# A change to a kernel

A Trainium2 kernel in raw Bass. Each change is traced through the code before it is run; then its result is given, and at the end why.

## The inputs

From the reference program:

~~~python
kernel_name = 'mk_cond_seq_d2_seqx_r8_a44a9b'
~~~

The reference program's inputs, by name, type and shape:

~~~text
x: float32 [16, 128, 128]
cond_1024: float32 [16, 128]
mask_BxS_bk1: bool [16, 128]
L0_cond_norm1_w: float32 [128]
L0_cond_film1_w: float32 [128, 256]
L0_cond_film1_b: float32 [256]
L0_cond_q_w: float32 [128, 128]
L0_cond_q_b: float32 [128]
L0_cond_k_w: float32 [128, 128]
L0_cond_k_b: float32 [128]
L0_cond_v_w: float32 [128, 128]
L0_cond_v_b: float32 [128]
L0_cond_proj_w: float32 [128, 128]
L0_cond_proj_b: float32 [128]
L0_cond_norm2_w: float32 [128]
L0_cond_film2_w: float32 [128, 256]
L0_cond_film2_b: float32 [256]
L0_cond_mlp_w1: float32 [128, 512]
L0_cond_mlp_b1: float32 [512]
L0_cond_mlp_w2: float32 [512, 128]
L0_cond_mlp_b2: float32 [128]
L1_cond_qkv_w: float32 [384, 128]
L1_cond_qkv_b: float32 [384]
L1_cond_proj_w: float32 [128, 128]
L1_cond_proj_b: float32 [128]
L1_cond_fc1_w: float32 [512, 128]
L1_cond_fc1_b: float32 [512]
L1_cond_fc2_w: float32 [128, 512]
L1_cond_fc2_b: float32 [128]
L1_cond_ada_w: float32 [768, 128]
L1_cond_ada_b: float32 [768]
~~~

## The kernel

This version passes the check below. Parts that the changes do not touch are left out, as marked.

~~~python
from contextlib import ExitStack
import concourse.bass as bass
from concourse import mybir
F32 = mybir.dt.float32
F32R = mybir.dt.float32r
BF16 = mybir.dt.bfloat16
I32 = mybir.dt.int32
ALU = mybir.AluOpType
ACT = mybir.ActivationFunctionType
AX = mybir.AxisListType
B, N, C = 16, 128, 128
H, HD = 16, 8
F = 4 * C
FC = F // C
G = 4
EPS = 1e-6
MASKED = -1e9
MASK_ROW, MAX_ROW = HD, HD + 1
SCORE_ROWS, SHIFT_ROWS = HD + 1, HD + 2
_W = [("cond", B), ("film1", 2 * C), ("film2", 2 * C), ("cols0", 16), ("q", C), ("k", C), ("vt", C),
      ("proj", C), ("x_end", 0), ("mlp1", F), ("mlp2", F), ("m_end", 0), ("ada", 6 * C),
      ("cols1", 16), ("q1", C), ("k1", C), ("v1", C), ("proj1", C), ("fc1", F), ("fc2", F)]
# ... lines 23 to 26 left out
W_ALL = _n
_R = [("proj_b", C), ("mlp_b2", C), ("proj1_b", C), ("fc2_b", C), ("gate_b", 2 * C)]
# ... lines 29 to 32 left out
R_ALL = _n
def build(nc, x, weights, rows, mask, gates, out):
    with ExitStack() as ctx:
        def sb(name, shape, dt=F32):
            return ctx.enter_context(nc.sbuf_tensor(name, shape, dt))
        def sem(name):
            return ctx.enter_context(nc.semaphore(name))
        W = sb("W", [128, W_ALL])
        R = sb("R", [128, R_ALL])
# ... lines 42 to 51 left out
        half = sb("half", [N, B])
        ident = sb("ident", [128, 128])
        xn = [sb(f"xn{u}", [N, G, C]) for u in range(2)]
        hT = [sb(f"hT{u}", [C, G, N]) for u in range(2)]
# ... lines 56 to 73 left out
        gate = sb("gate", [N, B, 2, C])
        pbias1 = sb("pbias1", [N, C])
        bcol1 = sb("bcol1", [C, N])
        gtmp = sb("gtmp", [N, G, C])
        mask_i = sb("mask_i", [128, B, N], I32)
        mask_b = sb("mask_b", [128, B, N], BF16)
        mask_ri = sb("mask_ri", [B, N], I32)
        aug = sb("aug", [B, 3, N])
        spare = sb("spare", [N, 1])
        xc = [sb(f"xc{u}", [N, C]) for u in range(2)]
        hc = [sb(f"hc{u}", [C, N]) for u in range(2)]
        q_sb = [sb(f"q_sb{u}", [128, N]) for u in range(2)]
        k_sb = [sb(f"k_sb{u}", [128, N]) for u in range(2)]
        q_pad = sb("q_pad", [128, B, 4, N])
        k_pad = sb("k_pad", [128, B, 4, N])
        vx = [sb(f"vx{u}", [N, 8 * 64]) for u in range(4)]
        nm = [sb(f"nm{u}", [N, 16]) for u in range(2)]
        nmT = [sb(f"nmT{u}", [16, N]) for u in range(2)]
        pT = [shared[:, 4 * u:4 * u + 4] for u in range(2)]
        oT = [sb(f"oT{u}", [128, 2, N]) for u in range(2)]
        rden = [sb(f"rden{u}", [N, 16]) for u in range(2)]
        on = [sb(f"on{u}", [N, 16, HD]) for u in range(2)]
        onT = [sb(f"onT{u}", [C, N]) for u in range(2)]
        attn = [sb(f"attn{u}", [N, C]) for u in range(2)]
        gated = [sb(f"gated{u}", [N, C]) for u in range(2)]
        ps = ctx.enter_context(nc.psum_tensor("ps", [128, 8, 512], F32))
        def bank(i):
            return ps[:, i, :].rearrange("p (g n) -> p g n", g=G)
        def w(name, size=C, at=0):
            a = W_AT[name] + at
            return W[:, a:a + size]
        def row(name, size=C, at=0):
            a = R_AT[name] + at
            return R[:, a:a + size]
        def col(name, j):
            return w(name, 1, j)
        COL = {"q_b": 0, "k_b": 1, "v_b": 2, "n1": 3, "n2": 4, "film1": 5, "film2": 7, "mlp_b1": 9}
        COL1 = {"ada": 0, "v_b": 6, "fc1": 7, "q_b": 11, "k_b": 12}
        names = """x_in0 x_in1 x_in2 x_in3 w_film w_attn0 w_ada w_mlp0 w_block1 rows_in mask_in mask_rin gate_out gate_in y_out
            ident_ok half_ok spare_ok stats_ok film_mm film_one film_ok silu_e silu_one silu_ok
            ada_mm ada_ok gate_ok bias_mm wvp_mm wvp_ok bias_ok bcol_ok pbias_ok aug_ok aug_in maskb_ok c_vinit
            a_pow a_xn a_xb a_T a_h a_Q a_K a_V a_qT a_kT a_v a_S a_max a_exp a_PT a_pT a_PV a_rden a_res
            b_pow b_xn b_xb b_T b_h b_M1 b_gelu b_M2 b_res
            c_pow c_xb c_gp c_xc c_Tx c_h c_Q c_KV c_q c_k c_v c_qs0 c_qs1 c_ks0 c_ks1
            c_S c_max c_NT c_nm c_nms0 c_nms1 c_T c_exp c_PV c_oT c_T2 c_rden c_on c_T3 c_onT c_pr c_at c_ga c_res c_st
            d_pow d_xn d_xb d_T d_h d_M1 d_gelu d_M2 d_gm d_gp d_res""".split()
        s = {n: sem(n) for n in names}
        PER_GROUP = 2 * G + 2
        def stats_end(k, g):
            return PER_GROUP * (G * k + g + 1)
        UP = (2, 3, 0, 1)
        block = ctx.enter_context(nc.Block())
        @block.sync
        def _(sp):
            sp.dma_start(xs[:, 0:G], x[:, 0:G]).then_inc(s["x_in0"], 16)
            for n, (a, b) in enumerate((("q", "x_end"), ("ada", "q1"), ("mlp1", "m_end"), ("q1", None))):
                a, b = W_AT[a], W_AT[b] if b else W_ALL
                sp.dma_start(W[:, a:b], weights[:, a:b]).then_inc(s[("w_attn0", "w_ada", "w_mlp0", "w_block1")[n]], 16)
                if n == 0:
                    for g in range(1, 4):
                        sp.dma_start(xs[:, G * g:G * g + G], x[:, G * g:G * g + G]).then_inc(s[f"x_in{g}"], 16)
            sp.wait_ge(s["aug_ok"], 3)
            for k, (to, at) in enumerate(((q_pad, MASK_ROW), (k_pad, MASK_ROW), (k_pad, MAX_ROW))):
                for r in range(4):
                    p = 32 * r + at
                    sp.dma_start(to[p:p + 1], aug[:, k, :].unsqueeze(1).broadcast_to((B, 4, N))).then_inc(s["aug_in"], 16)
            sp.wait_ge(s["gate_ok"], 1)
            sp.dma_start(gates, gate_rows[:].rearrange("b g c -> b (g c)")).then_inc(s["gate_out"], 16)
            sp.wait_ge(s["gate_out"], 16)
            sp.dma_start(gate[:], gates.rearrange("b f -> (b f)").partition_broadcast(128)).then_inc(s["gate_in"], 16)
            def spread(to, of, b, signal):
                for r in range(4):
                    sp.dma_start(to[32 * r:32 * r + HD, b], of[b % 2][32 * r:32 * r + 32]).then_inc(s[signal + "01"[b % 2]], 16)
            def front_k(b):
                sp.wait_ge(s["c_k"], b + 1)
                spread(k_pad, k_sb, b, "c_ks")
            def front_q(b):
                sp.wait_ge(s["c_q"], b + 1)
                spread(q_pad, q_sb, b, "c_qs")
            def shift(b):
                sp.wait_ge(s["c_nm"], b + 1)
                sp.dma_start(q_pad[MAX_ROW:128:32, b], nmT[b % 2][:]).then_inc(s["c_nms" + "01"[b % 2]], 16)
            front_q(0)
# ... lines 157 to 167 left out
            sp.wait_ge(s["y_out"], 5 * 16)
        @block.tensor
        def _(pe):
            mm = nc.tensor.matmul
            def transposes(dst, src, signal):
                for j in range(G):
                    ins = nc.tensor.transpose(dst[:, j], src[:, j], ident[:])
                ins.then_inc(signal, 1)
            def a_norm(g):
                pe.wait_ge(s["a_xn"], g + 1)
                transposes(bank(0), xn[g % 2], s["a_T"])
            def a_qk(g, n):
                if n == 0:
                    pe.wait_ge(s["a_h"], g + 1)
                mm(ps[:, 1 + n, :], w("qk"[n]), hT[g % 2][:], start=True, stop=True).then_inc(s[("a_Q", "a_K")[n]], 1)
            def a_value(g):
                pe.wait_ge(s["wvp_ok"], 1)
                for j in range(G):
                    ins = mm(bank(3)[:, j], hT[g % 2][:, j], wvp[:], start=True, stop=True, skip_group_check=True)
                ins.then_inc(s["a_V"], 1)
            def a_scores(g):
                u = g % 2
                pe.wait_ge(s["a_qT"], g + 1)
                pe.wait_ge(s["a_kT"], g + 1)
                for j in range(G):
                    ins = mm(bank(4 + 3 * u)[:, j], qT[u][:, j], kT[u][:, j], start=True, stop=True, skip_group_check=True)
                ins.then_inc(s["a_S"], 1)
                pe.wait_ge(s["a_v"], g + 1)
            def a_turn(g):
                pe.wait_ge(s["a_exp"], G * (g + 1))
                transposes(bank(5), p0[g % 2], s["a_PT"])
            def a_weighted(g):
                pe.wait_ge(s["a_pT"], g + 1)
                if g:
                    pe.wait_ge(s["a_res"], G * g)
                for j in range(G):
                    ins = mm(bank(6)[:, j], pT0[g % 2][:, j], v0[g % 2][:, j], start=True, stop=True, skip_group_check=True)
                ins.then_inc(s["a_PV"], 1)
            def m_norm(p, g, t_bank):
                pe.wait_ge(s[p + "xn"], g + 1)
                if g:
                    pe.wait_ge(s[p + "h"], g)
                transposes(bank(t_bank), xn[g % 2], s[p + "T"])
            def m_up(p, g, w1, h_bank, chunks=range(FC), some=slice(None)):
                for f in chunks[some]:
                    if f == chunks[0]:
                        pe.wait_ge(s[p + "h"], g + 1)
                    if g:
                        pe.wait_ge(s[p + "gelu"], FC * (g - 1) + chunks.index(f) + 1)
                    mm(ps[:, h_bank + f, :], w(w1, C, C * f), hT[g % 2][:], start=True, stop=True).then_inc(s[p + "M1"], 1)
            def m_down(p, g, w2, o_bank, js=range(G)):
                pe.wait_ge(s[p + "gelu"], FC * (g + 1))
                if p == "b_" and g:
                    pe.wait_ge(s["b_res"], g)
                if p == "d_" and g > 1:
                    pe.wait_ge(s["d_gm"], g - 1)
                for j in js:
                    for f in range(FC):
                        ins = mm(bank(o_bank)[:, j], hid[g % 2][:, f, j], w(w2, C, C * f),
                                 start=(f == 0), stop=(f == FC - 1), skip_group_check=True)
                    if j == G - 1 or (p == "d_" and j == G // 2 - 1):
                        ins.then_inc(s[p + "M2"], 1)
            def turn_x(b):
                pe.wait_ge(s["c_xc"], b + 1)
                if b:
                    pe.wait_ge(s["c_h"], b)
                if b > 1:
                    pe.wait_ge(s["c_k"], b - 1)
                    pe.wait_ge(s["c_v"], b - 1)
                nc.tensor.transpose(ps[:, 6, 0:N], xc[b % 2][:], ident[:]).then_inc(s["c_Tx"], 1)
            def project(b):
                u = b % 2
                pe.wait_ge(s["c_h"], b + 1)
                if b:
                    pe.wait_ge(s["c_q"], b)
                mm(ps[:, 7, 2 * N:3 * N], w("q1"), hc[u][:], start=True, stop=True).then_inc(s["c_Q"], 1)
                if b:
                    pe.wait_ge(s["c_k"], b)
                    pe.wait_ge(s["c_v"], b)
                mm(ps[:, 6, N:2 * N], w("k1"), hc[u][:], start=True, stop=True)
                mm(ps[:, 6, 2 * N:2 * N + C], hc[u][:], w("v1"), start=True, stop=True).then_inc(s["c_KV"], 1)
            def scores(b):
                pe.wait_ge(s["c_qs" + "01"[b % 2]], 64 * (b // 2 + 1))
                pe.wait_ge(s["c_ks" + "01"[b % 2]], 64 * (b // 2 + 1))
                if b:
                    pe.wait_ge(s["c_max"], 2 * b)
                if b > 1:
                    pe.wait_ge(s["c_exp"], 2 * (b - 2) + 1)
                for t in range(4):
                    for r in range(4):
                        some = slice(32 * r, 32 * r + SCORE_ROWS)
                        ins = mm(bank(r)[:, t], q_pad[some, b, t], k_pad[some, b, t], start=True, stop=True,
                                 skip_group_check=True)
                ins.then_inc(s["c_S"], 1)
            def scores_t(b):
                pe.wait_ge(s["c_nms" + "01"[b % 2]], 16 * (b // 2 + 1))
                if b + 1 < B:
                    pe.wait_ge(s["c_max"], 2 * (b + 1) + 1)
                else:
                    pe.wait_ge(s["c_exp"], 2 * (b - 1) + 1)
                if b == 0:
                    pe.wait_ge(s["b_res"], 4)
                else:
                    pe.wait_ge(s["c_oT"], b)
                if b > 1:
                    pe.wait_ge(s["c_onT"], b - 1)
                for t in range(4):
                    for r in range(4):
                        some = slice(32 * r, 32 * r + SHIFT_ROWS)
                        ins = mm(bank((0, 1, 4, 5)[r])[:, t], k_pad[some, b, t], q_pad[some, b, t], start=True, stop=True,
                                 skip_group_check=True)
                ins.then_inc(s["c_T"], 1)
            def turn_maxima(b):
                pe.wait_ge(s["c_max"], 2 * b + 2)
                nc.tensor.transpose(ps[0:16, 7, 3 * N:4 * N], nm[b % 2][:], ident[:]).then_inc(s["c_NT"], 1)
            def weighted(b):
                pe.wait_ge(s["c_exp"], 2 * b + 2)
                pe.wait_ge(s["c_v"], b + 1)
                v = vx[b % 4][:].rearrange("n (e j s c) -> n e j s c", e=2, j=4, s=2)
                p = pT[b % 2].rearrange("n (e s) j q -> n e j s q", e=2)
                for e in range(2):
                    for s2 in range(2):
                        for j in range(4):
                            ins = mm(ps[32 * j:32 * j + 32, 5, N * e:N * e + N], v[:, e, j, s2], p[:, e, j, s2],
                                     start=(s2 == 0), stop=(s2 == 1), skip_group_check=True)
                ins.then_inc(s["c_PV"], 1)
            def back_a(b):
                pe.wait_ge(s["c_oT"], b + 1)
                if b:
                    pe.wait_ge(s["c_at"], b)
                for e in range(2):
                    ins = nc.tensor.transpose(ps[:, 7, 128 * e:128 * e + 128], oT[b % 2][:, e], ident[:])
                ins.then_inc(s["c_T2"], 1)
            def back_b(b):
                pe.wait_ge(s["c_on"], b + 1)
                pe.wait_ge(s["c_exp"], min(2 * (b + 1) + 2, 2 * B))
                nc.tensor.transpose(ps[:, 4, 0:N], on[b % 2][:].rearrange("n h d -> n (h d)"), ident[:]).then_inc(s["c_T3"], 1)
            def back_c(b):
                pe.wait_ge(s["c_onT"], b + 1)
                pe.wait_ge(s["c_q"], min(b + 5, B))
                mm(ps[:, 7, 3 * N:3 * N + C], onT[b % 2][:], w("proj1"), start=True, stop=True).then_inc(s["c_pr"], 1)
            def step(b):
                if b < B:
                    scores(b)
                if 0 <= b - 3 < B:
                    back_b(b - 3)
                if 0 <= b - 2 < B:
                    weighted(b - 2)
                if 0 <= b - 3 < B:
                    back_c(b - 3)
                if b == B:
                    m_up("d_", 0, "fc1", 0, UP, slice(0, 2))
                if 0 <= b - 1 < B:
                    scores_t(b - 1)
                if 0 <= b - 2 < B:
                    back_a(b - 2)
                if b + 2 < B:
                    project(b + 2)
                if b + 3 < B:
                    turn_x(b + 3)
                if b < B:
                    turn_maxima(b)
            pe.wait_ge(s["w_film"], 16)
            for j in range(4):
                ins = mm(ps[:, 7, B * j:B * j + B], w(("film1", "film2")[j // 2], C, C * (j % 2)), w("cond", B),
                         start=(j == 0), stop=True, skip_group_check=True)
            ins.then_inc(s["film_mm"], 1)
            pe.wait_ge(s["ident_ok"], 2)
            a_norm(0)
            pe.wait_ge(s["w_attn0"], 16)
            mm(ps[:, 6, 0:C], w("vt"), w("proj"), start=True, stop=True).then_inc(s["wvp_mm"], 1)
            pe.wait_ge(s["bcol_ok"], 1)
            mm(ps[:, 5, 0:C], bcol[:], w("proj"), start=True, stop=True).then_inc(s["wvp_mm"], 1)
            a_qk(0, 0)
            a_norm(1)
# ... lines 343 to 365 left out
            for n, j in enumerate((1, 4, 0, 3)):
                ins = mm(ps[:, 7, B * n:B * n + B], w("ada", C, C * j), silu[:], start=(n == 0), stop=True,
                         skip_group_check=True)
            for n, j in enumerate((2, 5)):
                ins = mm(ps[0:B, 7, C * n + C:C * n + 2 * C], silu[:], w("ada", C, C * j), start=False, stop=True,
                         skip_group_check=True)
            ins.then_inc(s["ada_mm"], 1)
            m_up("b_", 1, "mlp1", 0)
            pe.wait_ge(s["a_res"], B)
            pe.wait_ge(s["w_block1"], 16)
            pe.wait_ge(s["bcol_ok"], 2)
            mm(ps[:, 6, 0:C], bcol1[:], w("proj1"), start=True, stop=True).then_inc(s["bias_mm"], 1)
            m_norm("b_", 2, 4)
            m_down("b_", 0, "mlp2", 5)
            m_up("b_", 2, "mlp1", 0)
            m_norm("b_", 3, 4)
            m_down("b_", 1, "mlp2", 5)
            pe.wait_ge(s["pbias_ok"], 1)
            turn_x(0)
            m_up("b_", 3, "mlp1", 0)
            pe.wait_ge(s["gate_ok"], 1)
            project(0)
            turn_x(1)
            m_down("b_", 2, "mlp2", 5)
            project(1)
            turn_x(2)
            m_down("b_", 3, "mlp2", 5)
            pe.wait_ge(s["c_vinit"], 8)
            pe.wait_ge(s["aug_in"], 12 * 16)
            pe.wait_ge(s["b_gelu"], FC * 4)
            for b in range(B):
                step(b)
            pe.wait_ge(s["c_v"], B)
            m_norm("d_", 0, 6)
            pe.wait_ge(s["c_max"], 2 * B)
            step(B)
            m_norm("d_", 1, 6)
            pe.wait_ge(s["c_exp"], 2 * B - 1)
            m_up("d_", 0, "fc1", 0, UP, slice(2, 4))
            step(B + 1)
            m_up("d_", 1, "fc1", 0, UP, slice(0, 2))
            step(B + 2)
            m_up("d_", 1, "fc1", 0, UP, slice(2, 4))
            m_norm("d_", 2, 6)
            pe.wait_ge(s["c_at"], B)
            m_down("d_", 0, "fc2", 7)
            m_up("d_", 2, "fc1", 0, UP)
# ... lines 413 to 419 left out
        def _(act):
            a = nc.scalar.activation
            act.dma_start(W[:, 0:W_AT["q"]], weights[:, 0:W_AT["q"]]).then_inc(s["w_film"], 16)
            act.dma_start(R[:, :], rows.partition_broadcast(128)).then_inc(s["rows_in"], 16)
            act.dma_start(mask_i[:], mask.rearrange("b n -> (b n)").partition_broadcast(128)).then_inc(s["mask_in"], 16)
            act.dma_start(mask_ri[:], mask).then_inc(s["mask_rin"], 16)
            act.wait_ge(s["w_film"], 16)
            a(cond_e[:], w("cond", B), ACT.Exp, scale=-1.0).then_inc(s["silu_e"], 1)
            def affine(p, g, k, src):
                act.wait_ge(s[p + "T"], g + 1)
                for j in range(G):
                    b = G * g + j
                    ins = a(hT[g % 2][:, j], src[:, j], ACT.Identity, bias=shift[:, k, b:b + 1],
                            scale=scale[:, k, b:b + 1])
                ins.then_inc(s[p + "h"], 1)
            def a_kv(g):
                act.wait_ge(s["a_K"], g + 1)
                a(kT[g % 2][:], bank(2), ACT.Identity, bias=col("cols0", COL["k_b"])).then_inc(s["a_kT"], 1)
                act.wait_ge(s["a_V"], g + 1)
                a(v0[g % 2][:], bank(3), ACT.Copy).then_inc(s["a_v"], 1)
            def a_exp(g):
                u = g % 2
                act.wait_ge(s["a_max"], g + 1)
                for j in range(G):
                    a(p0[u][:, j], bank(4 + 3 * u)[:, j], ACT.Exp, bias=amax[:, u, j:j + 1],
                      accum_out=aden[:, u, j:j + 1]).then_inc(s["a_exp"], 1)
            act.wait_ge(s["film_ok"], 2)
            affine("a_", 0, 0, bank(0))
            act.wait_ge(s["wvp_mm"], 1)
            a(wvp[:], ps[:, 6, 0:C], ACT.Copy).then_inc(s["wvp_ok"], 1)
            affine("a_", 1, 0, bank(0))
            a_kv(0)
# ... lines 452 to 459 left out
            def gelus(p, g, func, bcols, bat, h_bank, chunks=range(FC), some=slice(None)):
                for f in chunks[some]:
                    act.wait_ge(s[p + "M1"], FC * g + chunks.index(f) + 1)
                    if g > 1:
                        act.wait_ge(s[p + "M2"], (g - 1) * (2 if p == "d_" else 1))
                    a(hid[g % 2][:, f], bank(h_bank + f), func, bias=col(bcols, bat + f)).then_inc(s[p + "gelu"], 1)
            gelus("b_", 0, ACT.Gelu, "cols0", COL["mlp_b1"], 0)
            affine("b_", 1, 1, bank(4))
            gelus("b_", 1, ACT.Gelu, "cols0", COL["mlp_b1"], 0)
            affine("b_", 2, 1, bank(4))
            gelus("b_", 2, ACT.Gelu, "cols0", COL["mlp_b1"], 0)
            affine("b_", 3, 1, bank(4))
            def front_h(b):
                act.wait_ge(s["c_Tx"], b + 1)
                act.wait_ge(s["ada_ok"], 1)
                a(hc[b % 2][:], ps[:, 6, 0:N], ACT.Identity, bias=shift[:, 2, b:b + 1], scale=scale[:, 2, b:b + 1])\
                    .then_inc(s["c_h"], 1)
            def front_k(b):
                act.wait_ge(s["c_KV"], b + 1)
                a(k_sb[b % 2][:], ps[:, 6, N:2 * N], ACT.Identity, bias=col("cols1", COL1["k_b"])).then_inc(s["c_k"], 1)
            def front_v(b):
                v = ps[:, 6, 2 * N:2 * N + C].rearrange("n (a k d) -> n a k d", k=2, d=HD)
                slots = vx[b % 4][:].rearrange("n (a z) -> n a z", z=64)
                for k in range(2):
                    ins = a(slots[:, :, 48 * k:48 * k + HD], v[:, :, k], ACT.Copy)
                ins.then_inc(s["c_v"], 1)
            def weights_of(b, e):
                act.wait_ge(s["c_T"], b + 1)
                a(pT[b % 2][:, 2 * e:2 * e + 2], ps[:, 4 * e:4 * e + 2, :].rearrange("n r (t q) -> n r t q", t=4),
                  ACT.Exp, scale=HD ** -0.5).then_inc(s["c_exp"], 1)
            def turned_o(b):
                act.wait_ge(s["c_T3"], b + 1)
                a(onT[b % 2][:], ps[:, 4, 0:N], ACT.Copy).then_inc(s["c_onT"], 1)
            def back_o(b):
                act.wait_ge(s["c_PV"], b + 1)
                a(oT[b % 2][:], ps[:, 5, 0:2 * N].rearrange("p (e n) -> p e n", e=2), ACT.Copy).then_inc(s["c_oT"], 1)
            def projected(b):
                act.wait_ge(s["c_pr"], b + 1)
                if b > 1:
                    act.wait_ge(s["c_ga"], b - 1)
                a(attn[b % 2][:], ps[:, 7, 3 * N:3 * N + C], ACT.Copy).then_inc(s["c_at"], 1)
            def step(b):
                if 0 <= b - 2 < B - 1:
                    weights_of(b - 2, 1)
                if b + 2 < B:
                    front_h(b + 2)
                if 0 <= b - 3 < B:
                    turned_o(b - 3)
                if b + 1 < B:
                    front_k(b + 1)
                if 0 <= b - 2 < B:
                    back_o(b - 2)
                if b + 1 < B:
                    front_v(b + 1)
                if 0 <= b - 3 < B:
                    projected(b - 3)
                if 0 <= b - 1 < B:
                    weights_of(b - 1, 0)
            gelu = ACT.Gelu_apprx_tanh
            def d_gelus(g, some=slice(None)):
                gelus("d_", g, gelu, "cols1", COL1["fc1"], 0, UP, some)
            front_h(0)
            gelus("b_", 3, ACT.Gelu, "cols0", COL["mlp_b1"], 0)
            act.wait_ge(s["c_vinit"], 4)
            front_h(1)
            front_k(0)
            front_v(0)
            act.wait_ge(s["spare_ok"], 1)
            a(spare[:], spare[:], ACT.Exp)
            for b in range(B):
                step(b)
            affine("d_", 0, 3, bank(6))
            step(B)
            weights_of(B - 1, 1)
            affine("d_", 1, 3, bank(6))
            d_gelus(0, slice(0, 1))
            step(B + 1)
            d_gelus(0, slice(1, 2))
            step(B + 2)
# ... lines 539 to 545 left out
        def _(dve):
# ... lines 547 to 549 left out
            def statistics(k, g):
# ... lines 551 to 561 left out
                if k < 2:
                    v.tensor_tensor(mean_sq[:], agg[:, :, 0], agg[:, :, 0], ALU.mult).then_inc(ok, 1)
                    dve.wait_ge(ok, base + 2 * G + 1)
                    v.scalar_tensor_tensor(out=ve, in0=agg[:, :, 1], scalar=EPS, in1=mean_sq[:], op0=ALU.add, op1=ALU.add)\
# ... lines 566 to 569 left out
            def d_norm(g):
                dve.wait_ge(s["d_pow"], g + 1)
                if g > 1:
                    dve.wait_ge(s["d_T"], g - 1)
                for j in range(G):
                    b = G * g + j
                    ins = v.tensor_scalar(xn[g % 2][:, j], xs[:, b], mean[:, 1, b:b + 1], rstd[:, 3, b:b + 1],
                                          ALU.subtract, ALU.mult)
                ins.then_inc(s["d_xn"], 1)
            dve.wait_ge(s["x_in0"], 16)
# ... lines 580 to 587 left out
            for k, n in enumerate(("n1", "n2")):
                v.tensor_scalar(scale[:, k, :], scale[:, k, :], col("cols0", COL[n]), None, ALU.mult)\
                    .then_inc(s["film_ok"], 1)
            dve.wait_ge(s["x_in1"], 16)
# ... lines 592 to 597 left out
            def a_q(g):
                dve.wait_ge(s["a_Q"], g + 1)
                v.tensor_scalar(qT[g % 2][:], bank(1), col("cols0", COL["q_b"]), C ** -0.5, ALU.add, ALU.mult)\
                    .then_inc(s["a_qT"], 1)
            def a_max(g):
                u = g % 2
                dve.wait_ge(s["a_S"], g + 1)
                v.tensor_reduce(amax[:, u, :], bank(4 + 3 * u), AX.X, ALU.max, negate=True).then_inc(s["a_max"], 1)
            def a_turn(g):
                dve.wait_ge(s["a_PT"], g + 1)
                v.tensor_copy(pT0[g % 2][:], bank(5)).then_inc(s["a_pT"], 1)
            def a_residual(g):
                u = g % 2
                dve.wait_ge(s["a_exp"], G * (g + 1))
                v.reciprocal(arden[:, u, :], aden[:, u, :]).then_inc(s["a_rden"], 1)
                dve.wait_ge(s["a_rden"], g + 1)
                dve.wait_ge(s["a_xb"], g + 1)
                dve.wait_ge(s["a_PV"], g + 1)
                for j in range(G):
                    b = G * g + j
                    v.scalar_tensor_tensor(out=xs[:, b], in0=bank(6)[:, j], scalar=arden[:, u, j:j + 1], in1=xb[:, b],
                                           op0=ALU.mult, op1=ALU.add).then_inc(s["a_res"], 1)
            a_q(0)
            dve.wait_ge(s["x_in3"], 16)
            statistics(0, 3)
            a_max(0)
            for g in range(4):
# ... lines 625 to 635 left out
                if g == 0:
                    dve.wait_ge(s["silu_e"], 1)
                    v.tensor_scalar(cond_s[:], cond_e[:], 1.0, None, ALU.add).then_inc(s["silu_one"], 1)
                    dve.wait_ge(s["silu_one"], 1)
                    v.reciprocal(cond_r[:], cond_s[:]).then_inc(s["silu_one"], 1)
                    dve.wait_ge(s["silu_one"], 2)
                    v.tensor_tensor(silu[:], w("cond", B), cond_r[:], ALU.mult).then_inc(s["silu_ok"], 1)
            statistics(1, 3)
            def b_residual(g):
                b = G * g
                dve.wait_ge(s["b_M2"], g + 1)
                dve.wait_ge(s["b_xb"], g + 1)
                v.tensor_tensor(xs[:, b:b + G], bank(5), xb[:, b:b + G], ALU.add).then_inc(s["b_res"], 1)
                dve.wait_ge(s["b_res"], g + 1)
                statistics(2, g)
            def d_residual(g, j, n):
                b = G * g + j
                dve.wait_ge(s["d_M2"], 2 * g + (j + n) // 2)
                rows = slice(j, j + n)
                o = bank(6 if n < G and j else (7, 5)[g % 2])[:, rows]
                v.tensor_tensor(gmul[g % 2][:, rows], o, gate[:, b:b + n, 1, :], ALU.mult).then_inc(s["d_gm"], 1)
                dve.wait_ge(s["d_gm"], g + 1 + j // 2)
                dve.wait_ge(s["d_xb"], g + 1)
                v.tensor_tensor(xs[:, b:b + n], gmul[g % 2][:, rows], xb[:, b:b + n], ALU.add).then_inc(s["d_res"], 1)
# ... lines 660 to 670 left out
            def front_q(b):
                dve.wait_ge(s["c_Q"], b + 1)
                dve.wait_ge(s["maskb_ok"], 1)
                v.scalar_tensor_tensor(out=q_sb[b % 2][:], in0=ps[:, 7, 2 * N:3 * N], scalar=col("cols1", COL1["q_b"]),
                                       in1=mask_b[:, b], op0=ALU.add, op1=ALU.mult).then_inc(s["c_q"], 1)
            def maxima(b):
                dve.wait_ge(s["c_S"], b + 1)
                for e in range(2):
                    v.tensor_reduce(nm[b % 2][:, 8 * e:8 * e + 8],
                                    ps[:, 2 * e:2 * e + 2, :].rearrange("n r (t k) -> n (r t) k", t=4), AX.X, ALU.max,
                                    negate=True).then_inc(s["c_max"], 1)
            def turned_max(b):
                dve.wait_ge(s["c_NT"], b + 1)
                v.tensor_copy(nmT[b % 2][:], ps[0:16, 7, 3 * N:4 * N]).then_inc(s["c_nm"], 1)
            def normalise(b):
                o = ps[:, 7, 0:256].rearrange("n (h z) -> n h z", z=16)
                dve.wait_ge(s["c_T2"], b + 1)
                v.reciprocal(rden[b % 2][:], o[:, :, HD]).then_inc(s["c_rden"], 1)
                dve.wait_ge(s["c_rden"], b + 1)
                v.tensor_tensor(on[b % 2][:], o[:, :, 0:HD], rden[b % 2][:].unsqueeze(2).broadcast_to((N, 16, HD)), ALU.mult)\
                    .then_inc(s["c_on"], 1)
            def next_statistics(b):
                dve.wait_ge(s["c_res"], b + 1)
                v.bn_stats(bn_c[:], xs[:, b]).then_inc(s["c_st"], 1)
                dve.wait_ge(s["c_st"], 4 * b + 1)
                v.bn_aggr(agg_c[:], bn_c[:]).then_inc(s["c_st"], 1)
                dve.wait_ge(s["c_st"], 4 * b + 2)
                v.tensor_scalar(var_eps[:, 3, b:b + 1], agg_c[:, 1:2], EPS, None, ALU.add).then_inc(s["c_st"], 1)
                v.tensor_copy(mean[:, 1, b:b + 1], agg_c[:, 0:1]).then_inc(s["c_st"], 1)
            def step(b):
                if b < B:
                    maxima(b)
                    turned_max(b)
                if 0 <= b - 2 < B:
                    normalise(b - 2)
                if b + 2 < B:
                    front_q(b + 2)
                if 0 <= b - 4 < B:
                    next_statistics(b - 4)
# ... lines 710 to 730 left out
        def _(pool):
            p = nc.gpsimd
            p.memset(ident[:], 0.0).then_inc(s["ident_ok"], 1)
            pool.wait_ge(s["ident_ok"], 1)
            p.affine_select(out=ident[:], in_=ident[:], compare_op=ALU.not_equal, fill=1.0, base=0,
                            pattern=[[-1, 128]], channel_multiplier=1).then_inc(s["ident_ok"], 1)
            p.memset(aug[:, 2, :], 1.0).then_inc(s["aug_ok"], 1)
            def root(k, g, signal):
                if k < 3:
                    pool.wait_ge(s["stats_ok"], stats_end(k, g))
                else:
                    pool.wait_ge(s["c_st"], 4 * G * (g + 1))
                pool.wait_ge(s["half_ok"], 1)
                p.tensor_tensor(rstd[:, k, G * g:G * g + G], var_eps[:, k, G * g:G * g + G], half[:, 0:G], ALU.pow)\
                    .then_inc(signal, 1)
            def bias_add(g, bias, signal):
                b = G * g
                p.tensor_tensor(xb[:, b:b + G], xs[:, b:b + G], bias.unsqueeze(1).broadcast_to((N, G, C)), ALU.add)\
                    .then_inc(signal, 1)
            def norm(k, g, p_):
                root(k, g, s[p_ + "pow"])
                pool.wait_ge(s[p_ + "pow"], g + 1)
                if g > 1:
                    pool.wait_ge(s[p_ + "T"], g - 1)
                elif k == 1:
                    pool.wait_ge(s["a_T"], g + 3)
                for j in range(G):
                    b = G * g + j
                    ins = p.tensor_scalar(xn[g % 2][:, j], xs[:, b], rstd[:, k, b:b + 1], 0.0, ALU.mult, ALU.add)
                ins.then_inc(s[p_ + "xn"], 1)
            norm(0, 0, "a_")
            pool.wait_ge(s["ident_ok"], 2)
            pool.wait_ge(s["w_film"], 16)
            p.tensor_scalar(bcol[:], ident[:], 0.0, col("cols0", COL["v_b"]), ALU.mult, ALU.add).then_inc(s["bcol_ok"], 1)
            norm(0, 1, "a_")
            pool.wait_ge(s["bias_ok"], 1)
            bias_add(0, bias_a[:], s["a_xb"])
            norm(0, 2, "a_")
            bias_add(1, bias_a[:], s["a_xb"])
            norm(0, 3, "a_")
            bias_add(2, bias_a[:], s["a_xb"])
            bias_add(3, bias_a[:], s["a_xb"])
            for u in range(4):
                p.memset(vx[u][:], 0.0).then_inc(s["c_vinit"], 1)
            pool.wait_ge(s["c_vinit"], 4)
            for t in vx:
                for k in range(2):
                    z = t[:].rearrange("n (a z) -> n a z", z=64)[:, :, 48 * k + HD:48 * k + HD + 1]
                    ins = p.memset(z, 1.0)
                ins.then_inc(s["c_vinit"], 1)
            def next_bias(g):
                pool.wait_ge(s["a_res"], G * (g + 1))
                bias_add(g, row("mlp_b2"), s["b_xb"])
            pool.wait_ge(s["rows_in"], 16)
            norm(1, 0, "b_")
            next_bias(0)
            pool.wait_ge(s["w_ada"], 16)
            p.tensor_scalar(bcol1[:], ident[:], 0.0, col("cols1", COL1["v_b"]), ALU.mult, ALU.add).then_inc(s["bcol_ok"], 1)
            pool.wait_ge(s["mask_rin"], 16)
            p.tensor_scalar(aug[:, 0, :], mask_ri[:], 1.0, 0.0, ALU.mult, ALU.add).then_inc(s["aug_ok"], 1)
            p.tensor_scalar(aug[:, 1, :], mask_ri[:], -MASKED, MASKED, ALU.mult, ALU.add).then_inc(s["aug_ok"], 1)
            norm(1, 1, "b_")
            next_bias(1)
            pool.wait_ge(s["mask_in"], 16)
            p.tensor_scalar(mask_b[:].rearrange("p b n -> p (b n)"), mask_i[:].rearrange("p b n -> p (b n)"), 1.0, 0.0,
                            ALU.mult, ALU.add).then_inc(s["maskb_ok"], 1)
            norm(1, 2, "b_")
            next_bias(2)
            norm(1, 3, "b_")
            next_bias(3)
            def front_x(b):
                pool.wait_ge(s["c_pow"], b // G + 1)
                if b > 1:
                    pool.wait_ge(s["c_Tx"], b - 1)
                p.tensor_scalar(xc[b % 2][:], xs[:, b], mean[:, 0, b:b + 1], rstd[:, 2, b:b + 1], ALU.subtract, ALU.mult)\
                    .then_inc(s["c_xc"], 1)
            def prepare(b):
                p.tensor_tensor(gtmp[:, b % 2], gate[:, b, 0, :], pbias1[:], ALU.mult).then_inc(s["c_gp"], 1)
                pool.wait_ge(s["c_gp"], b + 1)
                p.tensor_tensor(xb[:, b], xs[:, b], gtmp[:, b % 2], ALU.add).then_inc(s["c_xb"], 1)
            def residual(b):
                pool.wait_ge(s["c_at"], b + 1)
                p.tensor_tensor(gated[b % 2][:], attn[b % 2][:], gate[:, b, 0, :], ALU.mult).then_inc(s["c_ga"], 1)
                pool.wait_ge(s["c_ga"], b + 1)
                pool.wait_ge(s["c_xb"], b + 1)
                p.tensor_tensor(xs[:, b], gated[b % 2][:], xb[:, b], ALU.add).then_inc(s["c_res"], 1)
            root(2, 0, s["c_pow"])
            for b in range(3):
                front_x(b)
            pool.wait_ge(s["gate_in"], 16)
            pool.wait_ge(s["pbias_ok"], 1)
            for b in range(B + 3):
                if b + 3 < B:
# ... lines 824 to 832 left out
            def d_bias(g):
                b = G * g
                pool.wait_ge(s["c_res"], b + G)
                p.tensor_tensor(gtmp[:], gate[:, b:b + G, 1, :], row("fc2_b").unsqueeze(1).broadcast_to((N, G, C)),
                                ALU.mult).then_inc(s["d_gp"], 1)
                pool.wait_ge(s["d_gp"], g + 1)
                p.tensor_tensor(xb[:, b:b + G], xs[:, b:b + G], gtmp[:], ALU.add).then_inc(s["d_xb"], 1)
                pool.wait_ge(s["d_xb"], g + 1)
            d_bias(0)
            root(3, 3, s["d_pow"])
            for g in range(1, 4):
                d_bias(g)
def kernel(**inputs):
# ... lines 846 to 851 left out
    def columns(*vectors):
        cols = np.concatenate([v.reshape(-1, 128) for v in vectors]).T
        return np.concatenate([cols, np.zeros((128, 16 - cols.shape[1]), np.float32)], axis=1)
# ... lines 855 to 877 left out
    aps = [nc.dram_tensor(n, v.shape, mybir.dt.from_np(v.dtype), kind="ExternalInput").ap() for n, v in in_map.items()]
    gates = nc.dram_tensor("gates", (B, 2 * C), F32, kind="Internal").ap()
    out = nc.dram_tensor("out", (N, B, C), F32, kind="ExternalOutput").ap()
# ... lines 881 to 884 left out
~~~

## The check

Each version is built for the chip and then run in the instruction-level simulator with its race detector on. The run must end, and the outputs must be finite and agree with the reference within bounds. A version can fail by a data race, a semaphore race, a deadlock, NaN or inf, wrong values, a read of memory that it has not written, or a refusal by the build. The simulator fills memory that was never written with NaN and refuses most reads of bytes that still belong to an earlier tile. The race detector takes semaphore waits and drains, with what follows from them, as order. Queue order serves between TensorE's matmuls and transposes, except in the row-tile case below; on another engine it does not order a compute instruction's write after an earlier compute instruction's read, whatever the distance. It also counts as data races, when nothing orders them, two engines on one PSUM bank and 32-partition quadrant, reads included; two matmuls from different row tiles of one tiling mode into one bank and quadrant; and two Pool instructions in which different Q7 cores both read or both write the same 16 partitions, the cores being counted from each operand's start partition. A wait on an engine's compute instruction covers its earlier compute instructions. Most reads of SBUF or PSUM bytes last written under another tensor's name are refused, padding included.

## Change 1, to the kernel above

~~~diff
--- before.py
+++ after.py
@@ -86,13 +86,12 @@
         k_sb = [sb(f"k_sb{u}", [128, N]) for u in range(2)]
         q_pad = sb("q_pad", [128, B, 4, N])
         k_pad = sb("k_pad", [128, B, 4, N])
-        vx = [sb(f"vx{u}", [N, 8 * 64]) for u in range(4)]
+        vx = [sb(f"vx{u}", [N, 4, 160]) for u in range(4)]
+        ones = sb("ones", [N, 160])
         nm = [sb(f"nm{u}", [N, 16]) for u in range(2)]
         nmT = [sb(f"nmT{u}", [16, N]) for u in range(2)]
         pT = [shared[:, 4 * u:4 * u + 4] for u in range(2)]
-        oT = [sb(f"oT{u}", [128, 2, N]) for u in range(2)]
-        rden = [sb(f"rden{u}", [N, 16]) for u in range(2)]
-        on = [sb(f"on{u}", [N, 16, HD]) for u in range(2)]
+        rden = [sb(f"rden{u}", [C, N]) for u in range(2)]
         onT = [sb(f"onT{u}", [C, N]) for u in range(2)]
         attn = [sb(f"attn{u}", [N, C]) for u in range(2)]
         gated = [sb(f"gated{u}", [N, C]) for u in range(2)]
@@ -115,7 +114,7 @@
             a_pow a_xn a_xb a_T a_h a_Q a_K a_V a_qT a_kT a_v a_S a_max a_exp a_PT a_pT a_PV a_rden a_res
             b_pow b_xn b_xb b_T b_h b_M1 b_gelu b_M2 b_res
             c_pow c_xb c_gp c_xc c_Tx c_h c_Q c_KV c_q c_k c_v c_qs0 c_qs1 c_ks0 c_ks1
-            c_S c_max c_NT c_nm c_nms0 c_nms1 c_T c_exp c_PV c_oT c_T2 c_rden c_on c_T3 c_onT c_pr c_at c_ga c_res c_st
+            c_S c_max c_NT c_nm c_nms0 c_nms1 c_T c_exp c_PV c_rden c_onT c_pr c_at c_ga c_res c_st
             d_pow d_xn d_xb d_T d_h d_M1 d_gelu d_M2 d_gm d_gp d_res""".split()
         s = {n: sem(n) for n in names}
         PER_GROUP = 2 * G + 2
@@ -268,9 +267,9 @@
                 if b == 0:
                     pe.wait_ge(s["b_res"], 4)
                 else:
-                    pe.wait_ge(s["c_oT"], b)
+                    pe.wait_ge(s["c_exp"], 2 * b)
                 if b > 1:
-                    pe.wait_ge(s["c_onT"], b - 1)
+                    pe.wait_ge(s["c_at"], b - 1)
                 for t in range(4):
                     for r in range(4):
                         some = slice(32 * r, 32 * r + SHIFT_ROWS)
@@ -283,44 +282,39 @@
             def weighted(b):
                 pe.wait_ge(s["c_exp"], 2 * b + 2)
                 pe.wait_ge(s["c_v"], b + 1)
-                v = vx[b % 4][:].rearrange("n (e j s c) -> n e j s c", e=2, j=4, s=2)
-                p = pT[b % 2].rearrange("n (e s) j q -> n e j s q", e=2)
-                for e in range(2):
-                    for s2 in range(2):
-                        for j in range(4):
-                            ins = mm(ps[32 * j:32 * j + 32, 5, N * e:N * e + N], v[:, e, j, s2], p[:, e, j, s2],
-                                     start=(s2 == 0), stop=(s2 == 1), skip_group_check=True)
+                pe.wait_ge(s["c_q"], min(b + 4, B))
+                pe.wait_ge(s["c_nm"], min(b + 2, B))
+                if b:
+                    pe.wait_ge(s["c_onT"], b)
+                for i in range(4):
+                    for j in range(4):
+                        h = 4 * j + i
+                        mm(ps[32 * j:32 * j + 32, 7, 0:N], vx[b % 4][:, j, 32 * i:32 * i + 32],
+                           pT[b % 2][:, 2 * (h // 8) + h % 2, h % 8 // 2], start=(i == 0), stop=(i == 3), skip_group_check=True)
+                for i in range(4):
+                    for j in range(4):
+                        h = 4 * j + i
+                        ins = mm(ps[32 * j:32 * j + 32, 7, N:2 * N], ones[:, 32 * i:32 * i + 32],
+                                 pT[b % 2][:, 2 * (h // 8) + h % 2, h % 8 // 2], start=(i == 0), stop=(i == 3),
+                                 skip_group_check=True)
                 ins.then_inc(s["c_PV"], 1)
-            def back_a(b):
-                pe.wait_ge(s["c_oT"], b + 1)
+            def back(b):
+                pe.wait_ge(s["c_onT"], b + 1)
                 if b:
                     pe.wait_ge(s["c_at"], b)
-                for e in range(2):
-                    ins = nc.tensor.transpose(ps[:, 7, 128 * e:128 * e + 128], oT[b % 2][:, e], ident[:])
-                ins.then_inc(s["c_T2"], 1)
-            def back_b(b):
-                pe.wait_ge(s["c_on"], b + 1)
                 pe.wait_ge(s["c_exp"], min(2 * (b + 1) + 2, 2 * B))
-                nc.tensor.transpose(ps[:, 4, 0:N], on[b % 2][:].rearrange("n h d -> n (h d)"), ident[:]).then_inc(s["c_T3"], 1)
-            def back_c(b):
-                pe.wait_ge(s["c_onT"], b + 1)
-                pe.wait_ge(s["c_q"], min(b + 5, B))
-                mm(ps[:, 7, 3 * N:3 * N + C], onT[b % 2][:], w("proj1"), start=True, stop=True).then_inc(s["c_pr"], 1)
+                mm(ps[:, 4, 0:C], onT[b % 2][:], w("proj1"), start=True, stop=True).then_inc(s["c_pr"], 1)
             def step(b):
                 if b < B:
                     scores(b)
                 if 0 <= b - 3 < B:
-                    back_b(b - 3)
+                    back(b - 3)
                 if 0 <= b - 2 < B:
                     weighted(b - 2)
-                if 0 <= b - 3 < B:
-                    back_c(b - 3)
                 if b == B:
                     m_up("d_", 0, "fc1", 0, UP, slice(0, 2))
                 if 0 <= b - 1 < B:
                     scores_t(b - 1)
-                if 0 <= b - 2 < B:
-                    back_a(b - 2)
                 if b + 2 < B:
                     project(b + 2)
                 if b + 3 < B:
@@ -390,7 +384,7 @@
             project(1)
             turn_x(2)
             m_down("b_", 3, "mlp2", 5)
-            pe.wait_ge(s["c_vinit"], 8)
+            pe.wait_ge(s["c_vinit"], 6)
             pe.wait_ge(s["aug_in"], 12 * 16)
             pe.wait_ge(s["b_gelu"], FC * 4)
             for b in range(B):
@@ -478,41 +472,28 @@
                 act.wait_ge(s["c_KV"], b + 1)
                 a(k_sb[b % 2][:], ps[:, 6, N:2 * N], ACT.Identity, bias=col("cols1", COL1["k_b"])).then_inc(s["c_k"], 1)
             def front_v(b):
-                v = ps[:, 6, 2 * N:2 * N + C].rearrange("n (a k d) -> n a k d", k=2, d=HD)
-                slots = vx[b % 4][:].rearrange("n (a z) -> n a z", z=64)
-                for k in range(2):
-                    ins = a(slots[:, :, 48 * k:48 * k + HD], v[:, :, k], ACT.Copy)
-                ins.then_inc(s["c_v"], 1)
+                a(vx[b % 4][:].rearrange("n j (i z) -> n j i z", z=40)[:, :, :, 0:HD],
+                  ps[:, 6, 2 * N:2 * N + C].rearrange("n (j i d) -> n j i d", i=4, d=HD), ACT.Copy).then_inc(s["c_v"], 1)
             def weights_of(b, e):
                 act.wait_ge(s["c_T"], b + 1)
                 a(pT[b % 2][:, 2 * e:2 * e + 2], ps[:, 4 * e:4 * e + 2, :].rearrange("n r (t q) -> n r t q", t=4),
                   ACT.Exp, scale=HD ** -0.5).then_inc(s["c_exp"], 1)
-            def turned_o(b):
-                act.wait_ge(s["c_T3"], b + 1)
-                a(onT[b % 2][:], ps[:, 4, 0:N], ACT.Copy).then_inc(s["c_onT"], 1)
-            def back_o(b):
-                act.wait_ge(s["c_PV"], b + 1)
-                a(oT[b % 2][:], ps[:, 5, 0:2 * N].rearrange("p (e n) -> p e n", e=2), ACT.Copy).then_inc(s["c_oT"], 1)
             def projected(b):
                 act.wait_ge(s["c_pr"], b + 1)
                 if b > 1:
                     act.wait_ge(s["c_ga"], b - 1)
-                a(attn[b % 2][:], ps[:, 7, 3 * N:3 * N + C], ACT.Copy).then_inc(s["c_at"], 1)
+                a(attn[b % 2][:], ps[:, 4, 0:C], ACT.Copy).then_inc(s["c_at"], 1)
             def step(b):
                 if 0 <= b - 2 < B - 1:
                     weights_of(b - 2, 1)
                 if b + 2 < B:
                     front_h(b + 2)
                 if 0 <= b - 3 < B:
-                    turned_o(b - 3)
+                    projected(b - 3)
                 if b + 1 < B:
                     front_k(b + 1)
-                if 0 <= b - 2 < B:
-                    back_o(b - 2)
                 if b + 1 < B:
                     front_v(b + 1)
-                if 0 <= b - 3 < B:
-                    projected(b - 3)
                 if 0 <= b - 1 < B:
                     weights_of(b - 1, 0)
             gelu = ACT.Gelu_apprx_tanh
@@ -520,7 +501,7 @@
                 gelus("d_", g, gelu, "cols1", COL1["fc1"], 0, UP, some)
             front_h(0)
             gelus("b_", 3, ACT.Gelu, "cols0", COL["mlp_b1"], 0)
-            act.wait_ge(s["c_vinit"], 4)
+            act.wait_ge(s["c_vinit"], 5)
             front_h(1)
             front_k(0)
             front_v(0)
@@ -683,12 +664,10 @@
                 dve.wait_ge(s["c_NT"], b + 1)
                 v.tensor_copy(nmT[b % 2][:], ps[0:16, 7, 3 * N:4 * N]).then_inc(s["c_nm"], 1)
             def normalise(b):
-                o = ps[:, 7, 0:256].rearrange("n (h z) -> n h z", z=16)
-                dve.wait_ge(s["c_T2"], b + 1)
-                v.reciprocal(rden[b % 2][:], o[:, :, HD]).then_inc(s["c_rden"], 1)
+                dve.wait_ge(s["c_PV"], b + 1)
+                v.reciprocal(rden[b % 2][:], ps[:, 7, N:2 * N]).then_inc(s["c_rden"], 1)
                 dve.wait_ge(s["c_rden"], b + 1)
-                v.tensor_tensor(on[b % 2][:], o[:, :, 0:HD], rden[b % 2][:].unsqueeze(2).broadcast_to((N, 16, HD)), ALU.mult)\
-                    .then_inc(s["c_on"], 1)
+                v.tensor_tensor(onT[b % 2][:], ps[:, 7, 0:N], rden[b % 2][:], ALU.mult).then_inc(s["c_onT"], 1)
             def next_statistics(b):
                 dve.wait_ge(s["c_res"], b + 1)
                 v.bn_stats(bn_c[:], xs[:, b]).then_inc(s["c_st"], 1)
@@ -772,12 +751,9 @@
             bias_add(3, bias_a[:], s["a_xb"])
             for u in range(4):
                 p.memset(vx[u][:], 0.0).then_inc(s["c_vinit"], 1)
-            pool.wait_ge(s["c_vinit"], 4)
-            for t in vx:
-                for k in range(2):
-                    z = t[:].rearrange("n (a z) -> n a z", z=64)[:, :, 48 * k + HD:48 * k + HD + 1]
-                    ins = p.memset(z, 1.0)
-                ins.then_inc(s["c_vinit"], 1)
+            p.memset(ones[:], 0.0).then_inc(s["c_vinit"], 1)
+            pool.wait_ge(s["c_vinit"], 5)
+            p.memset(ones[:].rearrange("n (i z) -> n i z", z=40)[:, :, 0:HD], 1.0).then_inc(s["c_vinit"], 1)
             def next_bias(g):
                 pool.wait_ge(s["a_res"], G * (g + 1))
                 bias_add(g, row("mlp_b2"), s["b_xb"])
~~~

### Trace

1. Hunks in order.
- Buffers: `vx` becomes [N,4,160]; new `ones` [N,160]; `oT` and `on` go; `rden` becomes [C,N].
- Semaphores: `c_oT c_T2 c_on c_T3` go.
- `scores_t`: `c_oT>=b` becomes `c_exp>=2b`; `c_onT>=b-1` becomes `c_at>=b-1`.
- `weighted`: writes bank 7, columns 0:N and N:2N; new waits on `c_q`, `c_nm`, `c_onT`.
- `back_a/b/c` merge into `back`, which writes bank 4, 0:C. PE `step` is adjusted.
- PE waits `c_vinit>=6`.
- ACT: `front_v` is one copy; `turned_o` and `back_o` go; `projected` reads bank 4 and moves before `front_k`; ACT waits `c_vinit>=5`.
- DVE `normalise` reads bank 7 and writes `onT`.
- Pool: memsets of `ones`.

2. Initialisation. Pool gives four increments for `vx`, one for the zeroed `ones`, waits for 5, then the sixth. ACT's wait for 5 covers all `vx` zeroing, since the sixth follows Pool's own wait for 5. PE's wait for 6 covers everything. All 640 columns of `vx` and 160 of `ones` are written before a read.

3. Values. `front_v` puts head h=4j+i at `vx[:, j, 40i:40i+8]`. The window 32i:32i+32 holds it at offset 8i. For i=1 the window 32:64 holds 40:48 only; for i=3 the window 96:128 holds 120:128 only. Output partition 32j+8i+d = 8h+d, the row order `proj1` needs. `ones` has the same pattern and gives the denominator on the same 8 partitions.
Old head index: value slot a=4e+j, k=s2, so h=8e+2j+s2, with `pT` at [2e+s2, j]. The new index `[2*(h//8)+h%2, h%8//2]` is the same map; h=11 gives [3,1] both ways.

4. Written-bits. The Trainium skill, "PSUM — Partial Sum Buffer", states that a first matmul clears the bits of the whole bank over the quadrants it writes, and leaves the data. Each quadrant j finishes i=0..3 at columns 0:N before the denominator group starts, so only one group is open per quadrant. All of them use the full 128 rows, so no row tiles differ. `normalise` takes one PSUM input per instruction.

5. Deadlock? PE step b: `weighted(b-2)` needs `c_q>=b+2`, which is DVE `front_q(b+1)` in DVE step b-1, after `project(b+1)` in PE step b-1. It needs `c_nm>=b`, which is `turned_max(b-1)`, after `turn_maxima(b-1)`. It needs `c_onT>=b-2`, from `normalise(b-3)` in DVE step b-1. `back(b-3)` needs `c_exp>=2b-2`, which is `weights_of(b-2,1)`, first in ACT step b. `scores_t(b-1)` needs `c_at>=b-2`, which is `projected(b-3)` in ACT step b, after `back(b-3)`. At b=16, `weighted(14)` needs `c_q>=16` and `c_nm>=16`, both reachable. At b=17, `back(14)` needs `c_exp>=32`, given by `weights_of(B-1,1)` after ACT step 16. No cycle appears.

6. Bank 4. The writer `back(x)` waits for `c_exp>=2x+4`, so the exp read of banks 4 and 5 for sample x+1 is done, and `c_at>=x`. `projected(x)` waits on `c_pr`. The next writer, `scores_t(x+2)`, waits `c_at>=x+1`. This closes. Within PE's `step`, bank 5 is now written only by `scores_t(b)`, guarded by `c_exp>=2b` for b>0.

7. Bank 7, `weighted` against earlier DVE reads. `front_q`, `turned_max` and `normalise` of DVE step b-1 are covered by `c_q>=b+2`, `c_nm>=b` and `c_onT>=b-2`. This direction is ordered.

8. Bank 7, PE writes after `weighted(b-2)` against `normalise(b-2)`. DVE step b runs `maxima(b)`, `turned_max(b)`, `normalise(b-2)`, `front_q(b+2)`. `turned_max(b)` waits `c_NT>=b+1`, given by `turn_maxima(b)`, the last PE instruction of step b. That follows `project(b+2)` on the PE queue, and the Trainium skill, "TensorE: Matmul & The Clock Gate", states that matmuls complete in program order. So all bank 7 writes of step b end before `normalise(b-2)` starts. In step b+1 the first bank 7 write is `weighted(b-1)`, which waits `c_onT>=b-1`. Example b=5: `normalise(3)` raises `c_onT` to 4; `weighted(4)` waits for 4. `project` and `turn_maxima` use columns 2N:4N, so the data at 0:2N survive; their start flags clear bits only.

9. ACT reads in bank 7. The old `projected` read there is gone; `a_exp` reads for u=1 belong to the earlier phase. At steps 0 and 1 there is no `weighted`, so `project(3)` in step 1 writes bank 7 while `turned_max(0)` may read. Is that ordered? `project(3)` waits `c_q>=3`, which is `front_q(2)`, after `turned_max(0)` in DVE step 0, and a wait on a compute instruction covers earlier compute instructions of that engine. `turn_maxima(b)` waits `c_max>=2b+2`, in DVE step b, covering `front_q(b+1)` and `turned_max(b-1)`.

10. Tail. `normalise(14)` in DVE step 16 and `normalise(15)` wait on PE only through `c_PV`. After `weighted(14)` PE writes banks 2,3 (`m_up`), 0,1,4,5 (`scores_t(15)`) and 6 (`m_norm`). The next bank 7 write, `weighted(15)`, waits `c_onT>=15`. `m_down("d_",0,"fc2",7)` follows `c_at>=16`, which chains through `back(15)` to `normalise(15)`. The DVE tail order (lines 710 to 730) and PE lines 413 to 419 are left out.
`scores_t(15)` writes banks 0,1 after `c_exp>=30`. `m_up` on banks 0,1 waits `c_exp>=31`. Both stand.

11. SBUF reuse.
- `onT[x%2]`: `normalise(x)` overwrites what `back(x-2)` read. `back(x-2)` sits in PE step x+1, before `weighted(x)` in step x+2, and `c_PV>=x+1` covers it.
- `rden[x%2]`: DVE write after the DVE read in `normalise(x-2)`. DVE waits `c_PV>=x+1`; `weighted(x)` waited `c_onT>=x`, which covers that read.
- `pT[x%2]`: `weights_of(x,0)` waits `c_T>=x+1`; `scores_t(x)` in step x+1 comes after `weighted(x-2)` in step x.
- `vx[x%4]`: `front_v(x)` follows `front_k(x)`, which waits `c_KV>=x+1`; `project(x)` in step x-2 follows `weighted(x-4)` in that step.
- `attn`: the `c_ga` wait remains.

12. Removed waits. The old `scores_t(b)` wait on `c_oT` also implied exp reads of banks 0,1 for b-1; `c_exp>=2b` covers both halves. The old `back_c` wait on `c_q` guarded bank 7, which `back` no longer uses. The old `back_a` wait `c_at>=b` ordered later bank 6 writes? ACT step order matters here: `turn_x(b+3)` waits `c_h`, `c_k>=b+2`, `c_v>=b+2`, which are ACT step b's `front_k/v(b+1)`; `project(b+2)` waits the same counts and `c_h>=b+3`. These lines close bank 6 by themselves. In the tail `m_norm("d_",0,6)` follows `c_v>=16`, and later ones wait `d_h`.

13. Legality and space. The `front_v` operands are 4-D access patterns, fp32, PSUM to SBUF on ACT. Stationary operands are [128,32] and outputs start at partition 32j. Bytes per partition: `vx` +2048, `ones` +640, `rden` +896, `oT` -2048, `on` -1024, net +512. The total cannot be formed from the printed lines.

14. Weighing. No fault was found in values, ordering or initialisation. The riskiest new access is `normalise` reading bank 7 while PE also uses it for `project` and `turn_maxima`. It is closed by `c_NT>=b+1` in `turned_max` on one side and `pe.wait_ge(s["c_onT"], b)` in `weighted` on the other. The remaining risk lies in unprinted tail lines and the space total. The version is expected to pass.

Verdict before the run: it passes the check (chance of passing: 80 in 100).

### Result

The version passed the check. It also gave the right result on a Trainium2 chip.

## Why change 1 passed

A near version failed with a data race:

~~~text
PsumBankConflict: PSUM bank conflict (core 0): PE WRITE(ps) and the earlier DVE READ(ps) both use PSUM bank 7, partitions 0-31, and nothing orders them: the earlier instruction is DVE instruction #184 and engine PE is only synchronized with DVE instructions through #182.
[cut]
~~~

From that version to this one:

~~~diff
--- before.py
+++ after.py
@@ -269,4 +269,6 @@
                 else:
                     pe.wait_ge(s["c_exp"], 2 * b)
+                if b > 1:
+                    pe.wait_ge(s["c_at"], b - 1)
                 for t in range(4):
                     for r in range(4):
@@ -277,10 +279,10 @@
             def turn_maxima(b):
                 pe.wait_ge(s["c_max"], 2 * b + 2)
-                if b > 2:
-                    pe.wait_ge(s["c_at"], b - 2)
                 nc.tensor.transpose(ps[0:16, 7, 3 * N:4 * N], nm[b % 2][:], ident[:]).then_inc(s["c_NT"], 1)
             def weighted(b):
                 pe.wait_ge(s["c_exp"], 2 * b + 2)
                 pe.wait_ge(s["c_v"], b + 1)
+                pe.wait_ge(s["c_q"], min(b + 4, B))
+                pe.wait_ge(s["c_nm"], min(b + 2, B))
                 if b:
                     pe.wait_ge(s["c_onT"], b)
@@ -301,13 +303,13 @@
                 if b:
                     pe.wait_ge(s["c_at"], b)
-                pe.wait_ge(s["c_nm"], min(b + 3, B))
-                mm(ps[:, 7, 3 * N:3 * N + C], onT[b % 2][:], w("proj1"), start=True, stop=True).then_inc(s["c_pr"], 1)
+                pe.wait_ge(s["c_exp"], min(2 * (b + 1) + 2, 2 * B))
+                mm(ps[:, 4, 0:C], onT[b % 2][:], w("proj1"), start=True, stop=True).then_inc(s["c_pr"], 1)
             def step(b):
                 if b < B:
                     scores(b)
+                if 0 <= b - 3 < B:
+                    back(b - 3)
                 if 0 <= b - 2 < B:
                     weighted(b - 2)
-                if 0 <= b - 3 < B:
-                    back(b - 3)
                 if b == B:
                     m_up("d_", 0, "fc1", 0, UP, slice(0, 2))
@@ -481,5 +483,5 @@
                 if b > 1:
                     act.wait_ge(s["c_ga"], b - 1)
-                a(attn[b % 2][:], ps[:, 7, 3 * N:3 * N + C], ACT.Copy).then_inc(s["c_at"], 1)
+                a(attn[b % 2][:], ps[:, 4, 0:C], ACT.Copy).then_inc(s["c_at"], 1)
             def step(b):
                 if 0 <= b - 2 < B - 1:
@@ -487,10 +489,10 @@
                 if b + 2 < B:
                     front_h(b + 2)
+                if 0 <= b - 3 < B:
+                    projected(b - 3)
                 if b + 1 < B:
                     front_k(b + 1)
                 if b + 1 < B:
                     front_v(b + 1)
-                if 0 <= b - 3 < B:
-                    projected(b - 3)
                 if 0 <= b - 1 < B:
                     weights_of(b - 1, 0)
~~~

The change moves the `weighted` matmuls from bank 5 into bank 7. DVE also reads that bank in `front_q`, `turned_max` and `normalise`. The message states the deciding rule, and the Trainium skill's page "PSUM — Partial Sum Buffer" agrees: two engines on one bank and quadrant must be ordered, even at different columns.

In PE step n, `weighted(n-2)` is the first bank 7 write. The last DVE reads before it are `turned_max(n-1)`, `normalise(n-3)` and `front_q(n+1)`, in that order. The line `pe.wait_ge(s["c_q"], min(b + 4, B))` asks for `c_q>=n+2`, which `front_q(n+1)` gives. That wait covers all three reads.

Once `front_q` has run out, the other waits take over. `weighted(14)` waits `c_nm>=16` for `turned_max(15)` and `c_onT>=14` for `normalise(13)`.

The near version had neither the `c_q` nor the `c_nm` wait in `weighted`. For `weighted(0)` in step 2, DVE was covered only through `maxima(1)`, by `c_max>=4` in `scores(2)`. `turned_max(1)` and `front_q(3)` were left open. The message names PE WRITE against DVE READ in bank 7, partitions 0-31. That fits the `j=0` matmul, likely against `front_q(3)`: "#184" lies two instructions past "#182". Each wait removed alone: not run.

The trace in hindsight. Step 7 decided it. It matched `c_q>=b+2`, `c_nm>=b` and `c_onT>=b-2` to the DVE reads of bank 7, and the first two are the waits that `weighted` lacked in the near version, which had the `c_onT` wait already.

Steps 5 and 7 to 10 assumed that DVE runs its `step` in plain order. That driver and the DVE tail are in left-out lines. Step 10 flagged only the tail. Step 13 could not form the space total. The build and the run settle both doubts: the kernel fits, and the tail raised no race.

Step 14 ranked the `normalise` read as the riskiest access. The near run points instead to the `weighted` write against a DVE read that the `c_q` and `c_nm` waits now cover, likely that of `front_q`.

To carry over. When a matmul output moves into a PSUM bank that another engine reads at other columns, list that engine's reads of the bank in the preceding loop step. Check that the moved matmul waits on the last of them, on the first trip and in the tail where some readers drop out.
